# A change to a kernel

A Trainium2 kernel in raw Bass. Each change is traced through the code before it is run; then its result is given, and at the end why.

## The inputs

The reference program's inputs, by name, type and shape:

~~~text
x: float32 [32, 64, 1024]
itok_B_0_15: int32 [32]
condB_coeff: float32 [32]
mask_Bx4096x4096_ik1: int32 [32, 1024, 1024]
L0_cond_weights: float32 [16, 64, 64]
L0_cond2_W: float32 [1024, 1024]
L0_cond2_b: float32 [1024]
L0_ffn_w_int: int8 [1024, 1024]
L0_ffn_w_scale: float32 []
L0_ffn_bias: float32 [1024]
~~~

## The kernel

This version passes the check below. Parts that the changes do not touch are left out, as marked.

~~~python
from contextlib import ExitStack
import numpy as np
import concourse.bass as bass
from concourse import mybir
F32 = mybir.dt.float32
F32R = mybir.dt.float32r
BF16 = mybir.dt.bfloat16
I32 = mybir.dt.int32
I8 = mybir.dt.int8
U32 = mybir.dt.uint32
ALU = mybir.AluOpType
ACT = mybir.ActivationFunctionType
AX = mybir.AxisListType
P = 128
B, C, L = 32, 64, 1024
PAIRS = B * C // P
LAST = PAIRS - 1
HALF = L // 2
KC = L // P
QT = L // 4
TAU = QT + 2
TOPK = 6
NCOND = 16
MAGIC = 12582912.0
STEPS = 2 * KC
CHUNKS = PAIRS * STEPS
R = 10
LEAD = 2
ODD_STORED = tuple(range(3, LAST, 2))
EVEN_STORED = (4,)
LATE_STORED = (0, 1, 2)
LATE_TOP = LAST - 2
LATE_AT = {(8, 0): 2, (10, 0): 1, (12, 0): 0}
ON_CHIP = (6, 8, 10, 12, 14)
STORED = tuple(sorted(ODD_STORED + EVEN_STORED + LATE_STORED))
FWD_AT, EYE_AT, B2_AT, INV_AT = 0, QT, QT + P // 2, QT + P // 2 + KC
TABLE = INV_AT + TAU
ROW = L + B + 1
GAP = 104.0
KEEP = 0.8
HALVES = ((0, 0), (1, 0), (0, 1), (1, 1), (2, 0), (2, 1), (3, 0), (3, 1),
          (4, 0), (4, 1), (5, 0), (6, 0), (7, 0), (5, 1), (6, 1), (7, 1))
LOW_DONE = HALVES.index((7, 0))
DVE_STEPS = (1, 3, 4, 12, 13, 15)
DVE_FIRST = (1, 3, 5, 13, 15)
SIGNS_AHEAD = 4
POOL_WEIGHTS = 2
def bf16_words(a):
    bits = np.ascontiguousarray(a, dtype=np.float32).view(np.uint32)
    half = ((bits + 0x7FFF + ((bits >> 16) & 1)) >> 16).astype(np.uint16)
    return np.ascontiguousarray(half).view(np.int32)
def screen_tables():
    t = np.arange(QT) + 0.5
    k = 2 * np.arange(QT) + 1
    w = 2 * np.pi / L
    fwd = np.cos(w * np.outer(t, k)).reshape(2, P, QT).transpose(1, 0, 2).reshape(P, 2 * QT)
    inv = np.zeros((P, 2, TAU))
    inv[:, :, :QT + 1] = (2 / L * np.cos(w * np.outer(k, np.arange(QT + 1)))).reshape(2, P, QT + 1).transpose(1, 0, 2)
    return bf16_words(fwd), bf16_words(inv.reshape(P, 2 * TAU)), np.eye(P, dtype=np.float32)
def wait(eng, sem, value):
    if value > 0:
        eng.wait_ge(sem, value)
def by_dve(t):
    return (t - LEAD) % STEPS in (DVE_STEPS if t >= STEPS + LEAD else DVE_FIRST)
def dve_signs(t):
    return sum(by_dve(u) for u in range(t + 1))
def act_signs(t):
    return sum(not by_dve(u) for u in range(t + 1))
def linear_halves(p, s):
    if p == LAST - 1 and s >= 5:
        return [(p, h) for h in ((0, 1), (2,), (3, 4), (5,), (6, 7), (8,), (9, 10), (11,), (12, 13), (14,), (15,))[s - 5]]
    if s >= 5:
        return [(p, s - 5)]
    if s < 4 and p > 0:
        return [(p - 1, h) for h in ((11,), (12,), (13,), (14, 15))[s]]
    return []
LAST_HALVES = {1: (0,), 2: (1,), 3: (2, 3), 4: (4,), 5: (5, 6), 6: (7,), 7: (8, 9), 8: (10,), 9: (11, 12), 10: (13,),
               11: (14, 15)}
LAST_PARTS = (slice(0, HALF), slice(HALF, HALF + QT), slice(HALF + QT, L))
def rows_of(b):
    return slice(C * b, C * b + C)
def adaln_attn_ffn(nc, x_in, itok, mask, cond_w, w2t, wqt, consts, tables, t_eye, out):
# ... lines 83 to 85 left out
    x1_dram = nc.dram_tensor("x1_scratch", (PAIRS, P, L), F32, kind="Internal").ap()
    with ExitStack() as ctx:
        place = {}
        def sb(name, shape, dt):
            place[name] = -(-nc.sbuf_base // 32) * 32
            return ctx.enter_context(nc.sbuf_tensor(name, shape, dt))
        def over(earlier, name, shape, dt, skip=0):
            return nc.alloc_sbuf_tensor_at(name, shape, dt, offset=place[earlier] + skip)
        def ps(name, shape):
            return ctx.enter_context(nc.psum_tensor(name, shape, F32))
        def sem(name):
            return ctx.enter_context(nc.semaphore(name))
        w_hi, w_lo = sb("w_hi", [P, KC, L], F32R), sb("w_lo", [P, KC, L], F32R)
        w_raw = over("w_lo", "w_raw", [P, KC, L], F32)
        h2t = sb("h2t", [P, PAIRS, KC, P], F32)
        ring = sb("ring", [P, R, L], F32R)
# ... lines 102 to 104 left out
        x_odd = sb("x_odd", [P, L], F32)
        x_keep = [sb(f"x_keep{i}", [P, L], F32) for i in range(len(ON_CHIP))]
        y = over("h2t", "y", [P, L], F32, LAST * 4 * L)
        front = (LAST - 1) * 4 * L
        bias_row = sb("bias_row", [P, L], F32)
        eye = sb("eye", [P, P], F32)
        cond = [sb(f"cond{q}", [P, P], F32) for q in range(2)]
        const = sb("const", [P, B + 1], F32)
        tok = sb("tok", [1, B], I32)
        table = sb("table", [P, TABLE], I32)
        fwd = table[:, FWD_AT:FWD_AT + QT].bitcast(BF16).rearrange("p (c q) -> p c q", c=2)
        eye16 = table[:, EYE_AT:EYE_AT + P // 2].bitcast(BF16)
        bias2 = table[:, B2_AT:B2_AT + KC].bitcast(F32)
        inv = table[:, INV_AT:INV_AT + TAU].bitcast(BF16).rearrange("p (c q) -> p c q", c=2)
        ones = sb("ones", [P, 1], BF16)
        odd = over("h2t", "odd", [P, HALF], F32, front)
        fold = over("h2t", "fold", [P, QT], BF16, front + 2048)
        folded_t = over("h2t", "folded_t", [P, 2, P], BF16, front + 2560)
        power_t = over("h2t", "power_t", [P, 2, P], BF16, front + 3072)
        other, gap = sb("other", [P, 1], F32), sb("gap", [P, 1], F32)
        clear = sb("clear", [P, 1], BF16)
        flag = sb("flag", [1, 1], I32)
# ... lines 127 to 129 left out
        exp_sum = sb("exp_sum", [P, 1], F32)
        prob = sb("prob", [P, 8], F32)
        lag = sb("lag", [P, 8], U32)
        part_sum = sb("part_sum", [P, 2], F32)
        bit_u = over("h2t", "bit_u", [P, 10, 8], U32, front)
        bit, bit_not = (over("h2t", name, [P, 10, 8], F32, front + at) for name, at in (("bit", 320), ("bit_not", 640)))
        spare = [over(f"xs{q}", f"spare{q}", [P, 2, L], F32) for q in range(2)]
        amax_cols = sb("amax_cols", [P, PAIRS + 2], F32)
        both_rows = sb("both_rows", [P, C], F32)
# ... lines 139 to 142 left out
                ["amax", "amax_all", "zero", "rest", "quot", "xsc", "inv_scale", "both32"]))
        both = over("scalars", "both", [P, 1], BF16, 32 * 8)
        x_late = [over("h2t", f"x_late{i}", [P, L], F32, (LATE_TOP - i) * 4 * L) for i in range(len(LATE_STORED))]
        warm = over("h2t", "warm", [P, HALF], BF16, 8 * 4 * L)
        row = over("h2t", "row", [1, ROW], F32, 10 * 4 * L)
        ones_row = over("h2t", "ones_row", [1, P], F32, 9 * 4 * L)
        w_words = [over("h2t", "w_words0", [P, KC // 2, L // 4], I32, LAST * 4 * L),
                   over("bias_row", "w_words1", [P, KC // 2, L // 4], I32)]
        w_bf_a = over("xs0", "w_bf_a", [P, KC // 2, L], BF16)
        w_bf_b = over("w_lo", "w_bf_b", [P, KC // 2, L], BF16, 6 * 4 * L)
        q8 = over("ring", "q8", [P, 2, KC, P], BF16)
# ... lines 154 to 158 left out
        dif = [ps(f"dif{q}", [P, 2, HALF]) for q in range(2)]
        lin = ps("lin", [P, 2, HALF])
        ab = ps("ab", [P, 2, HALF])
        prod = [dif[0], dif[1], lin, ab]
        def last_part(j):
            return (ab[:, 0, :], ab[:, 1, 0:QT], dif[0][:, 0, 0:QT])[j]
        def quarters(bank):
            return ab[:, bank, :].rearrange("p (k r) -> p k r", k=4)
        def w_bf(k):
            return w_bf_a[:, k, :] if k < KC // 2 else w_bf_b[:, k - KC // 2, :]
        def w_i8(k):
            return w_words[k // (KC // 2)][:].bitcast(I8)[:, k % (KC // 2), :]
        def x_of(pair):
            if pair in LATE_STORED:
                return x_late[LATE_STORED.index(pair)]
            if pair % 2 == 0:
                return x_keep[ON_CHIP.index(pair) if pair in ON_CHIP else 0]
            return x_odd
        def h2_of(pair):
            return h2t[:, pair].rearrange("p k r -> p (k r)")
        def x1_of(pair):
            return back[:, STORED.index(pair), :] if pair in STORED else x_of(pair)[:]
        tok_in, table_in, eye_in, row_in = map(sem, ["tok_in", "table_in", "eye_in", "row_in"])
        x_in_s = [sem("x_in0"), sem("x_in1")]
        cond_in = [sem("cond_in0"), sem("cond_in1")]
        w_in = [sem(f"w_in{k}") for k in range(KC)]
        mask_in = [sem(f"mask_in{i}") for i in range(R // 2)]
        odd_stored, even_stored = sem("odd_stored"), sem("even_stored")
        late_stored = [sem(f"late_stored{i}") for i in range(len(LATE_STORED))]
        wq_in = [sem("wq_in0"), sem("wq_in1")]
        x1_back = [sem(f"x1_back{i}") for i in range(len(STORED))]
        stored = [sem(f"stored{i}") for i in range(4)]
        row_mm, y_mm, dt_mm, f_mm, corr_mm, flag_mm, xt_mm, ht_mm = map(
            sem, ["row_mm", "y_mm", "dt_mm", "f_mm", "corr_mm", "flag_mm", "xt_mm", "ht_mm"])
        sign_used, lin_first, lin_low, lin_mm = map(sem, ["sign_used", "lin_first", "lin_low", "lin_mm"])
# ... lines 194 to 199 left out
        warm_sb, odd_sb, fold_sb, other_sb, gap_sb, clear_sb, flag_sb, top_sb, x1_sb, xb_sb, general = map(
            sem, ["warm_sb", "odd_sb", "fold_sb", "other_sb", "gap_sb", "clear_sb", "flag_sb", "top_sb", "x1_sb",
                  "xb_sb", "general"])
        xt_lo_sb, dve_sign, s_sb, h2_sb, ht_sb, amax_sb, w_lo_sb = map(
            sem, ["xt_lo_sb", "dve_sign", "s_sb", "h2_sb", "ht_sb", "amax_sb", "w_lo_sb"])
        rows_sb, before_last_sb, last_dif_dve, wq_dve, amax_row_sb, sc_sb, scales = map(
            sem, ["rows_sb", "before_last_sb", "last_dif_dve", "wq_dve", "amax_row_sb", "sc_sb", "scales"])
# ... lines 207 to 209 left out
            sem, ["pool_const", "ones_sb", "w_hi_pool", "zero_rows", "amax_all_sb"])
        def high_done(k):
            return (w_hi_pool, k + 1) if k < POOL_WEIGHTS else (w_hi_act, k + 1 - POOL_WEIGHTS)
        block = ctx.enter_context(nc.Block())
        @block.sync
        def _(sp):
            def load_mask(u):
                wait(sp, sign_used, 2 * u + 2 - R)
                i = 2 * u % R
                sp.dma_start(ring_i[:, i:i + 2, :], mask_units[u]).then_inc(mask_in[u % (R // 2)], 16)
            def load_cond(pair, b):
                v = sp.value_load(tok[0:1, 2 * pair + b:2 * pair + b + 1], min_val=0, max_val=NCOND - 1)
                if b == 0:
                    wait(sp, y_mm, pair - 1)
                sp.dma_start(cond[pair % 2][rows_of(b), rows_of(b)], cond_w[v]).then_inc(cond_in[pair % 2], 16)
            def load_w(k):
                sp.dma_start(w_raw[:, k, :], w2t[:, k, :]).then_inc(w_in[k], 16)
            sp.dma_start(tok[:], itok.rearrange("(a n) -> a n", a=1)).then_inc(tok_in, 16)
            sp.wait_ge(tok_in, 16)
            sp.wait_ge(pool_const, 2)
            load_cond(0, 0)
            load_mask(0)
            load_cond(1, 0)
            load_cond(1, 1)
            load_w(0)
            load_w(1)
            load_mask(1)
            load_mask(2)
            load_w(2)
            load_mask(3)
            load_w(3)
            load_mask(4)
            for p in range(PAIRS):
                n, m = p + 1, p + 2
                for s in range(STEPS):
                    t = STEPS * p + s + R
                    if t < CHUNKS and s % 2 == 1:
                        load_mask(t // 2)
                    if p == 0 and s in (1, 3, 5, 7):
                        load_w(4 + s // 2)
                    if s == 2 and m < PAIRS:
                        load_cond(m, 0)
                    if s == 4 and m < PAIRS:
                        load_cond(m, 1)
                    if s == 11 and p == PAIRS - 2:
                        sp.wait_ge(x1_sb, PAIRS)
                        sp.dma_start(w_words[0][:], wqt[:, 0:KC // 2, :]).then_inc(wq_in[0], 16)
                    if s == 1 and p == LAST:
                        sp.wait_ge(xb_sb, PAIRS)
                        sp.dma_start(w_words[1][:], wqt[:, KC // 2:KC, :]).then_inc(wq_in[1], 16)
            sp.wait_ge(last_lin, 2)
            sp.wait_ge(odd_stored, 16 * len(ODD_STORED))
            sp.wait_ge(even_stored, 16 * len(EVEN_STORED))
            for i in range(len(LATE_STORED)):
                sp.wait_ge(late_stored[i], 16)
            for i, pair in enumerate(STORED):
                sp.dma_start(back[:, i, :], x1_dram[pair]).then_inc(x1_back[i], 16)
            for pair in range(PAIRS - 1):
                sp.wait_ge(res_sb, pair + 1)
                sp.dma_start(out_rows[pair], x1_of(pair)).then_inc(stored[pair % 4], 16)
            for j, cols in enumerate(LAST_PARTS):
                sp.wait_ge(last_res, j + 1)
                sp.dma_start(out_rows[LAST][:, cols], x1_of(LAST)[:, cols]).then_inc(stored[3], 16)
            for i in range(4):
                sp.wait_ge(stored[i], 16 * (PAIRS // 4 + (len(LAST_PARTS) - 1) * (i == 3)))
        @block.tensor
        def _(pe):
            def keep_warm(count, dst, data):
                for _ in range(count):
                    pe.matmul(dst, data[:, 0:P], data, start=True, stop=True)
            def cond_y(m, dst=ab):
                pe.wait_ge(x_in_s[m % 2], 16 * (m // 2 + 1))
                pe.wait_ge(cond_in[m % 2], 32 * (m // 2 + 1))
                if m > 1:
                    pe.wait_ge(xt_hi_sb, 2 * m)
                    pe.wait_ge(xt_lo_sb, 2 * m)
                for i in range(2):
                    mm = pe.matmul(dst[:, i, :], cond[m % 2][:], x_of(m)[:, i * HALF:(i + 1) * HALF], start=True, stop=True)
                mm.then_inc(y_mm, 1)
            def fold_transposed(n):
                pe.wait_ge(fold_sb, n + 1)
                pe.wait_ge(y_sb, n + 1)
                for c in range(2):
                    mm = pe.matmul(quarters(0)[:, c, :], fold[:, c * P:(c + 1) * P], eye16[:], start=True, stop=True)
                mm.then_inc(dt_mm, 1)
            def spectrum(n):
                pe.wait_ge(dt_sb, n + 1)
                for j in range(2):
                    for c in range(2):
                        mm = pe.matmul(quarters(1)[:, j, :], fwd[:, c, j * P:(j + 1) * P], folded_t[:, c, :],
                                       start=(c == 0), stop=(c == 1))
                mm.then_inc(f_mm, 1)
            def odd_correlation(n):
                pe.wait_ge(sq_sb, n + 1)
                for j in range(2):
                    mm = pe.matmul(ab[:, 0, 0:TAU], power_t[:, j, :], inv[:, j, :], start=(j == 0), stop=(j == 1))
                mm.then_inc(corr_mm, 1)
            def count_clear(n):
                pe.wait_ge(clear_sb, n + 1)
                pe.matmul(ab[0:1, 0, 0:1], clear[:], ones[:], start=True, stop=True).then_inc(flag_mm, 1)
            def transpose_x1(n):
                if n > 0:
                    pe.wait_ge(x1_sb, n + 1)
                if n > 0:
                    wait(pe, ht_sb, 2 * (n - 1))
                for half in range(2):
                    if n == 0:
                        pe.wait_ge(x1_half, half + 1)
                    for c in range(4):
                        k = 4 * half + c
                        mm = pe.transpose(quarters(half)[:, c, :], x_of(n)[:, 2 * P * (k // 2) + k % 2:2 * P * (k // 2 + 1):2], eye[:])
                    mm.then_inc(xt_mm, 1)
            def transpose_h2(o, half, bank):
                pe.wait_ge(h2_sb, 2 * o + 2)
                for c in range(4):
                    k = 4 * half + c
                    mm = pe.transpose(quarters(bank)[:, c, :], h2t[:, o, k, :], eye[:])
                mm.then_inc(ht_mm, 1)
# ... lines 328 to 347 left out
            def last_difference():
                for c in range(KC):
                    lhs = xs[LAST % 2][:, c, 2:4, :].rearrange("p a r -> p (a r)")
                    mm = pe.matmul(dif[1][:, 1, :], lhs, ring[:, (CHUNKS - KC + c) % R, HALF:L],
                                   start=(c == 0), stop=(c == KC - 1))
                mm.then_inc(last_sum, 1)
# ... lines 354 to 389 left out
            def linear_at(p, s):
                if p == LAST:
                    for h in LAST_HALVES.get(s, ()):
                        last_linear(h)
                else:
                    for pair, h in linear_halves(p, s):
                        linear(pair, h)
            def spread_row():
                pe.wait_ge(ones_sb, 2)
                pe.wait_ge(row_in, 16)
                pe.matmul(dif[0][:, 1, 0:B + 1], ones_row[:], row[:, L:ROW], start=True, stop=True).then_inc(row_mm, 1)
                for i in range(2):
                    mm = pe.matmul(dif[1][:, i, :], ones_row[:], row[:, i * HALF:(i + 1) * HALF], start=True, stop=True)
                mm.then_inc(row_mm, 1)
# ... lines 404 to 448 left out
                    mm = pe.transpose(quarters(half)[:, c, :], h2t[:, LAST, 4 * half + c, :], eye[:])
                mm.then_inc(ht_mm, 1)
            last_difference()
            bf16_row = table[:, FWD_AT:FWD_AT + QT].bitcast(BF16)
            pe.wait_ge(s_sb, B - 1)
            pe.wait_ge(rows_sb, 2)
            for half in range(2):
                pe.wait_ge((last_dif_act, last_dif_dve)[half], 1)
                for k in range(4 * half, 4 * half + 4):
                    mm = pe.matmul(lin[:, half, (k % 4) * C:(k % 4 + 1) * C], last_dif[:, k * P:(k + 1) * P],
                                   both_rows[:], start=True, stop=True)
                mm.then_inc(last_t, 1)
            keep_warm(20, dif[0][:, 0, :], bf16_row)
            pe.wait_ge(wq_dve, 4)
            pe.wait_ge(wq_act, 4)
            for pair in range(PAIRS):
# ... lines 465 to 474 left out
                pe.wait_ge(q_sb, pair)
                wait(pe, acc_sb, pair - 3)
                if pair == LAST:
                    for j, cols in enumerate(LAST_PARTS):
# ... lines 479 to 490 left out
        def _(act):
            def evac_y(m, src=ab):
                act.wait_ge(y_mm, m + 1)
                wait(act, x1_sb, m)
                nc.scalar.activation(y[:].rearrange("p (n c) -> p n c", n=2), src[:], ACT.Copy).then_inc(y_sb, 1)
            def evac_folded(n):
                act.wait_ge(dt_mm, n + 1)
                wait(act, f_mm, n)
                nc.scalar.activation(folded_t[:], quarters(0)[:, 0:2, :], ACT.Copy).then_inc(dt_sb, 1)
            def squares(n):
                act.wait_ge(f_mm, n + 1)
                wait(act, corr_mm, n)
                nc.scalar.activation(power_t[:], quarters(1)[:, 0:2, :], ACT.Square).then_inc(sq_sb, 1)
            def exponentials(n):
                act.wait_ge(top_sb, n + 1)
                nc.scalar.activation(expo[:, 0:TOPK], top[:, 0:TOPK], ACT.Exp, bias=neg_top[:, 0:1],
                                     accum_out=exp_sum[:, 0:1]).then_inc(exp_sb, 1)
            def xt_high(n):
                wait(act, lin_mm, n - 1)
                for half in range(2):
                    act.wait_ge(xt_mm, 2 * n + half + 1)
                    nc.scalar.activation(xs[n % 2][:, 4 * half:4 * half + 4, 0:4:3, :],
                                         quarters(half).rearrange("p k (a r) -> p k a r", a=2), ACT.Copy)\
                        .then_inc(xt_hi_sb, 1)
            def side_by_side(p, half):
                if half == 0:
                    wait(act, lin_first, p)
                else:
                    wait(act, lin_mm, p)
                ks = slice(4 * half, 4 * half + 4)
                act.wait_ge(xt_hi_sb, 2 * p + half + 1)
                nc.scalar.activation(xw[:, ks, :].rearrange("p k (a r) -> p k a r", a=2), xs[p % 2][:, ks, 0:4:3, :],
                                     ACT.Copy).then_inc(xw_sb, 1)
            def convert(t):
                if t < CHUNKS and not by_dve(t):
                    act.wait_ge(mask_in[t // 2 % (R // 2)], 16 * (t // R + 1))
                    nc.scalar.activation(ring[:, t % R, :], ring_i[:, t % R, :], ACT.Copy, scale=2.0, bias=-1.0)\
                        .then_inc(act_sign, 1)
            def scaled_other_part(b):
                act.wait_ge(sign_used, KC * b + KC)
                r, other_rows = rows_of(b % 2), rows_of(1 - b % 2)
                if 0 <= LATE_TOP - b // 2 < len(LATE_STORED):
                    act.wait_ge(late_stored[LATE_TOP - b // 2], 16)
                if b == 2 * LAST - 2:
                    act.wait_ge(x1_sb, PAIRS)
                if b == 2 * LAST:
                    act.wait_ge(wq_dve, KC // 2)
                nc.scalar.activation(h2_of(b // 2)[r, :].rearrange("p (n c) -> p n c", n=2), dif[b % 2][other_rows],
                                     ACT.Copy, scale=const[other_rows, b:b + 1]).then_inc(dif_sb, 1)
            def integer_weights(k):
                act.wait_ge(wq_in[k // (KC // 2)], 16)
                nc.scalar.activation(w_bf(k), w_i8(k), ACT.Copy).then_inc(wq_act, 1)
            def weights_high(k):
                act.wait_ge(w_in[k], 16)
                nc.scalar.activation(w_hi[:, k, :], w_raw[:, k, :], ACT.Copy).then_inc(w_hi_act, 1)
            def load_x(pair):
                if pair % 2 == 1:
                    wait(act, odd_stored, 16 * (pair // 2 - 1))
                elif pair - 2 in EVEN_STORED:
                    act.wait_ge(even_stored, 16 * (EVEN_STORED.index(pair - 2) + 1))
                act.dma_start(x_of(pair)[:], x_rows[pair]).then_inc(x_in_s[pair % 2], 16)
            def store_odd(n):
                act.wait_ge(xb_sb, n + 1)
                act.dma_start(x1_dram[n], x_of(n)[:]).then_inc(odd_stored, 16)
            def store_even(n):
                act.wait_ge(xb_sb, n + 1)
                act.dma_start(x1_dram[n], x_of(n)[:]).then_inc(even_stored, 16)
            def store_late(i):
                act.wait_ge(xb_sb, LATE_STORED[i] + 1)
                act.dma_start(x1_dram[LATE_STORED[i]], x_late[i][:]).then_inc(late_stored[i], 16)
            load_x(0)
            act.dma_start(table[:], tables).then_inc(table_in, 16)
            act.dma_start(row[:], consts).then_inc(row_in, 16)
            act.dma_start(eye[:], t_eye).then_inc(eye_in, 16)
            act.wait_ge(tok_in, 16)
# ... lines 566 to 568 left out
            load_x(1)
            act.wait_ge(y_mm, 1)
            nc.scalar.activation(y[:, HALF:L], ab[:, 1, :], ACT.Copy).then_inc(y_half, 1)
            act.wait_ge(odd_sb, 1)
            nc.scalar.activation(y[:, 0:HALF], ab[:, 0, :], ACT.Copy).then_inc(y_sb, 1)
            evac_folded(0)
            squares(0)
            act.wait_ge(row_mm, 1)
            nc.scalar.activation(const[:], dif[0][:, 1, 0:B + 1], ACT.Copy).then_inc(const_sb, 1)
            convert(0)
            act.wait_ge(row_mm, 2)
            nc.scalar.activation(bias_row[:].rearrange("p (n c) -> p n c", n=2), dif[1][:], ACT.Copy).then_inc(bias_sb, 1)
            convert(2)
            load_x(2)
# ... lines 583 to 586 left out
            for p in range(PAIRS):
                o, n, m = p - 1, p + 1, p + 2
                for s in range(STEPS):
# ... lines 590 to 606 left out
                        evac_y(m)
                    if s == 15 and n in ODD_STORED:
                        store_odd(n)
                    if s == 15 and n in EVEN_STORED:
                        store_even(n)
                    if (p, s) in LATE_AT:
                        store_late(LATE_AT[p, s])
                    if p == 0 and s in (15,):
# ... lines 615 to 626 left out
                    if p == LAST and s in (12, 13, 14):
                        act.wait_ge(last_lin, 2)
                        integer_weights(s - 8)
            act.wait_ge(sign_used, CHUNKS)
            nc.scalar.activation(last_dif[:, 0:HALF], dif[1][:, 0, :], ACT.Copy).then_inc(last_dif_act, 1)
            integer_weights(7)
# ... lines 633 to 646 left out
            def evac(pair):
                act.wait_ge(mm_done, pair + 1)
                wait(act, scaled_sb, pair - 1)
                nc.scalar.activation(acc[:, pair % 2, :].rearrange("p (n c) -> p n c", n=2), prod[pair % 4][:],
                                     ACT.Copy).then_inc(acc_sb, 1)
# ... lines 652 to 662 left out
        def _(dve):
            def folds(m):
                wait(dve, dt_mm, m)
                if m == 0:
                    dve.wait_ge(y_half, 1)
                    first, last = ab[:, 0, :], y[:, HALF:L]
                else:
                    dve.wait_ge(y_sb, m + 1)
                    first, last = y[:, 0:HALF], y[:, HALF:L]
                nc.vector.tensor_tensor(odd[:], first, last, ALU.subtract).then_inc(odd_sb, 1)
                dve.wait_ge(odd_sb, m + 1)
                first, last = odd[:, 0:QT], odd[:, HALF - 1:QT - 1:-1]
                nc.vector.tensor_tensor(fold[:], first, last, ALU.subtract).then_inc(fold_sb, 1)
            def screen(n):
                dve.wait_ge(corr_mm, n + 1)
                nc.vector.tensor_reduce(other[:], ab[:, 0, 1:QT + 1], AX.X, ALU.max, apply_absolute_value=True)\
                    .then_inc(other_sb, 1)
                dve.wait_ge(other_sb, n + 1)
                nc.vector.scalar_tensor_tensor(out=gap[:], in0=ab[:, 0, 0:1], scalar=KEEP, in1=other[:],
                                               op0=ALU.mult, op1=ALU.subtract).then_inc(gap_sb, 1)
                dve.wait_ge(gap_sb, n + 1)
                nc.vector.tensor_scalar(clear[:], gap[:], GAP, None, ALU.is_ge).then_inc(clear_sb, 1)
            def whole_softmax(n):
# ... lines 686 to 688 left out
                def step(ins):
                    done[0] += 1
                    ins.then_inc(general, 1)
                    return done[0]
                def again():
                    dve.sem_clear(general)
                    done[0] = 0
                wait(dve, exp_sb, n)
                step(nc.vector.tensor_copy(turned[:, 0:HALF], yq[:, HALF:L]))
                step(nc.vector.tensor_copy(turned[:, HALF:L], yq[:, 0:HALF]))
                dve.wait_ge(general, 2)
                again()
                with dve.Fori(0, HALF + 1) as tau:
                    nc.vector.tensor_tensor(odd[:], yq[:, 0:HALF], yq[:, bass.ds(tau, HALF)], ALU.mult)\
                        .then_inc(general, 1)
                    dve.wait_ge(general, 1)
                    nc.vector.tensor_reduce(part_sum[:, 0:1], odd[:], AX.X, ALU.add).then_inc(general, 1)
                    dve.wait_ge(general, 2)
                    nc.vector.tensor_tensor(odd[:], turned[:, 0:HALF], turned[:, bass.ds(tau, HALF)], ALU.mult)\
                        .then_inc(general, 1)
                    dve.wait_ge(general, 3)
                    nc.vector.tensor_reduce(part_sum[:, 1:2], odd[:], AX.X, ALU.add).then_inc(general, 1)
                    dve.wait_ge(general, 4)
                    nc.vector.tensor_tensor(corr[:, bass.ds(tau, 1)], part_sum[:, 0:1], part_sum[:, 1:2], ALU.add)\
                        .then_inc(general, 1)
                    dve.wait_ge(general, 5)
                    dve.sem_clear(general)
                step(nc.vector.tensor_copy(corr[:, HALF + 1:L], corr[:, HALF - 1:0:-1]))
                dve.wait_ge(general, 1)
# ... lines 718 to 727 left out
                for j in range(10):
                    last = step(nc.vector.tensor_scalar(bit_u[:, j, :], lag[:], j, 1, ALU.logical_shift_right,
                                                        ALU.bitwise_and))
                dve.wait_ge(general, last)
                last = step(nc.vector.tensor_copy(bit[:], bit_u[:]))
                dve.wait_ge(general, last)
                last = step(nc.vector.tensor_scalar(bit_not[:], bit[:], -1.0, 1.0, ALU.mult, ALU.add))
                dve.wait_ge(general, last)
# ... lines 736 to 778 left out
            def xt_low(n):
                for half in range(2):
                    dve.wait_ge(xt_hi_sb, 2 * n + half + 1)
                    ks = slice(4 * half, 4 * half + 4)
                    nc.vector.tensor_tensor(xs[n % 2][:, ks, 1:3, :],
                                            quarters(half).rearrange("p k (a r) -> p k a r", a=2),
                                            xs[n % 2][:, ks, 0:4:3, :].bitcast(F32), ALU.subtract).then_inc(xt_lo_sb, 1)
            def add_bias(n):
                if n == 0:
                    dve.wait_ge(bias_sb, 1)
                dve.wait_ge(xt_mm, 2 * n + 2)
                nc.vector.tensor_tensor(x_of(n)[:], x_of(n)[:], bias_row[:], ALU.add).then_inc(xb_sb, 1)
            def convert(t):
                if t < CHUNKS and by_dve(t):
                    dve.wait_ge(mask_in[t // 2 % (R // 2)], 16 * (t // R + 1))
                    nc.vector.tensor_scalar(ring[:, t % R, :], ring_i[:, t % R, :], 2.0, -1.0, ALU.mult, ALU.add)\
                        .then_inc(dve_sign, 1)
            def both_parts(b):
                dve.wait_ge(dif_sb, b + 1)
                r = rows_of(b % 2)
                part = h2_of(b // 2)[r, :].rearrange("p (n c) -> p n c", n=2)
                nc.vector.scalar_tensor_tensor(out=part, in0=dif[b % 2][r], scalar=const[r, b:b + 1], in1=part,
                                               op0=ALU.mult, op1=ALU.add).then_inc(s_sb, 1)
            def add_linear(o, i):
                dve.wait_ge(s_sb, 2 * o + 2)
                dve.wait_ge((lin_low, lin_mm)[i], o + 1)
                cols = slice(i * HALF, (i + 1) * HALF)
                nc.vector.tensor_tensor(h2_of(o)[:, cols], lin[:, i, :], h2_of(o)[:, cols], ALU.add).then_inc(h2_sb, 1)
            def evac_h2(o, half, bank):
                dve.wait_ge(ht_mm, 2 * o + half + 1)
                ks = slice(4 * half, 4 * half + 4)
                nc.vector.tensor_tensor(h2t[:, o, ks, :], quarters(bank),
                                        bias2[:, ks].unsqueeze(2).broadcast_to([P, 4, P]), ALU.add).then_inc(ht_sb, 1)
            def abs_max(o):
                dve.wait_ge(ht_sb, 2 * o + 2)
                nc.vector.tensor_reduce(amax_cols[:, o:o + 1], h2t[:, o].rearrange("p k r -> p (k r)"), AX.X,
                                        ALU.max, apply_absolute_value=True).then_inc(amax_sb, 1)
            def abs_max_of(part, column):
                nc.vector.tensor_reduce(amax_cols[:, column:column + 1], part, AX.XY, ALU.max,
                                        apply_absolute_value=True).then_inc(amax_sb, 1)
            def add_last_linear(i):
                dve.wait_ge(last_lin, i + 1)
                dve.wait_ge(s_sb, B - 1)
                dve.wait_ge(zero_rows, 1)
                cols = slice(i * HALF, (i + 1) * HALF)
                part = (ab[:, 0, :], lin[:, 1, :])[i]
                nc.vector.tensor_tensor(h2_of(LAST)[:, cols], part, h2_of(LAST)[:, cols], ALU.add)\
                    .then_inc(before_last_sb, 1)
            def weights_low(k):
                dve.wait_ge(*high_done(k))
                nc.vector.tensor_tensor(w_lo[:, k, :], w_raw[:, k, :], w_hi[:, k, :].bitcast(F32), ALU.subtract)\
                    .then_inc(w_lo_sb, 1)
            def rows_of_last():
                nc.vector.tensor_tensor(both_rows[:], eye[:, 0:C], eye[:, C:P], ALU.add).then_inc(rows_sb, 1)
                dve.wait_ge(rows_sb, 1)
                nc.vector.tensor_scalar(both_rows[:], both_rows[:], const[:, B - 1:B], None, ALU.mult)\
                    .then_inc(rows_sb, 1)
            def integer_weights(k):
                dve.wait_ge(wq_in[k // (KC // 2)], 16)
                nc.vector.tensor_copy(w_bf(k), w_i8(k)).then_inc(wq_dve, 1)
            nc.vector.memset(warm[:], 1.0).then_inc(warm_sb, 1)
            nc.vector.memset(top[:], 0.0)
            nc.vector.memset(neg_top[:], 0.0)
# ... lines 842 to 849 left out
            convert(5)
            dve.wait_ge(const_sb, 1)
            dve.wait_ge(table_in, 16)
            dve.wait_ge(eye_in, 16)
            for p in range(PAIRS):
                o, n, m = p - 1, p + 1, p + 2
                for s in range(STEPS):
# ... lines 857 to 887 left out
                        abs_max(o)
                    if s == 12 and n < PAIRS:
                        xt_low(n)
                    if s == 13 and 1 < n < PAIRS:
                        add_bias(n)
                    if s == 15 and m < PAIRS:
                        folds(m)
# ... lines 895 to 902 left out
            dve.wait_ge(last_sum, 1)
            nc.vector.tensor_copy(last_dif[:, HALF:L], dif[1][:, 1, :]).then_inc(last_dif_dve, 1)
            for half in range(2):
                ks = slice(4 * half, 4 * half + 4)
# ... lines 907 to 931 left out
            def quantize(pair):
                b = pair % 2
                wait(dve, mm_done, pair - 1)
                if pair == 0:
                    src = h2t[:, 0].rearrange("p k r -> p (k r)")
                    for j in range(4):
                        cols = slice(j * QT, (j + 1) * QT)
                        part = rnd[:, 0, cols]
                        if j == 0:
                            nc.vector.tensor_scalar(part, src[:, cols], inv_scale[:, 0:1], MAGIC, ALU.mult, ALU.add)\
                                .then_inc(own_rnd, 1)
                            dve.wait_ge(own_rnd, 1)
                        else:
                            dve.wait_ge(first_rnd, j)
                        nc.vector.tensor_scalar(part, part, MAGIC + 127.0, MAGIC - 127.0, ALU.min, ALU.max)\
                            .then_inc(first_low, 1)
                        dve.wait_ge(first_low, j + 1)
                        nc.vector.tensor_scalar(q8[:, 0, 2 * j:2 * j + 2].rearrange("p k r -> p (k r)"), part,
                                                MAGIC, None, ALU.subtract).then_inc(first_q, 1)
                    nc.vector.tensor_tensor(both[:], xsc[:], const[:, B:B + 1], ALU.mult).then_inc(sc_sb, 1)
                    dve.wait_ge(sc_sb, 6)
                    nc.vector.tensor_copy(both32[:], both[:]).then_inc(sc_sb, 1)
                    dve.wait_ge(sc_sb, 7)
                    return
                dve.wait_ge(rnd_sb, pair)
                nc.vector.tensor_scalar(rnd[:, b, :], rnd[:, b, :], MAGIC + 127.0, MAGIC - 127.0, ALU.min, ALU.max)\
                    .then_inc(low_sb, 1)
                dve.wait_ge(low_sb, pair)
                nc.vector.tensor_scalar(q8[:, b].rearrange("p k r -> p (k r)"), rnd[:, b, :], MAGIC, None,
                                        ALU.subtract).then_inc(q_sb, 1)
            def finish(pair):
                b = pair % 2
                dve.wait_ge(acc_sb, pair + 1)
                wait(dve, res_sb, pair - 1)
                nc.vector.tensor_scalar(scaled[:, b, :], acc[:, b, :], both32[:, 0:1], None, ALU.mult)\
                    .then_inc(scaled_sb, 1)
                dve.wait_ge(scaled_sb, pair + 1)
                if pair in STORED:
                    dve.wait_ge(x1_back[STORED.index(pair)], 16)
                nc.vector.tensor_tensor(x1_of(pair), scaled[:, b, :], x1_of(pair), ALU.add).then_inc(res_sb, 1)
            for pair in range(PAIRS):
                quantize(pair)
                if pair >= 2:
                    finish(pair - 2)
            finish(PAIRS - 2)
            dve.wait_ge(res_sb, PAIRS - 2)
            for j, cols in enumerate(LAST_PARTS):
                dve.wait_ge(last_acc, j + 1)
# ... lines 980 to 985 left out
        def _(pool):
            for q in range(2):
                nc.gpsimd.memset(cond[q][:], 0.0).then_inc(pool_const, 1)
            nc.gpsimd.memset(ones_row[:], 1.0).then_inc(ones_sb, 1)
            nc.gpsimd.memset(ones[:], 1.0).then_inc(ones_sb, 1)
            nc.gpsimd.memset(magic[:], MAGIC)
            for k in range(POOL_WEIGHTS):
                pool.wait_ge(w_in[k], 16)
                nc.gpsimd.tensor_copy(w_hi[:, k, :], w_raw[:, k, :]).then_inc(w_hi_pool, 1)
            pool.wait_ge(wq_dve, KC // 2)
            nc.gpsimd.memset(h2_of(LAST)[C:P, :], 0.0).then_inc(zero_rows, 1)
            pool.wait_ge(amax_row_sb, 1)
            nc.gpsimd.partition_all_reduce(amax_all[:], amax[:], P, bass.bass_isa.ReduceOp.max).then_inc(amax_all_sb, 1)
def kernel(x, itok_B_0_15, condB_coeff, mask_Bx4096x4096_ik1, L0_cond_weights, L0_cond2_W, L0_cond2_b,
# ... lines 1000 to 1003 left out
    def rows_to_partitions(a):
        return np.ascontiguousarray(a.reshape(KC, P, L).transpose(1, 0, 2))
    def row_pairs_to_partitions(a):
        return np.ascontiguousarray(a.reshape(KC // 2, P, 2, L).transpose(1, 0, 2, 3).reshape(P, KC, L))
# ... lines 1008 to 1021 left out
    args = [nc.dram_tensor(f"in_{k}", a.shape, mybir.dt.from_np(a.dtype), kind="ExternalInput").ap()
            for k, a in arrays.items()]
    out = nc.dram_tensor("out", (B, C, L), F32, kind="ExternalOutput").ap()
# ... lines 1025 to 1028 left out
~~~

## The check

Each version is built for the chip and then run in the instruction-level simulator with its race detector on. The run must end, and the outputs must be finite and agree with the reference within bounds. A version can fail by a data race, a semaphore race, a deadlock, NaN or inf, wrong values, a read of memory that it has not written, or a refusal by the build. The simulator fills memory that was never written with NaN and refuses most reads of bytes that still belong to an earlier tile.

## Change 1, to the kernel above

~~~diff
--- before.py
+++ after.py
@@ -27,12 +27,11 @@
 R = 10
 LEAD = 2
 ODD_STORED = tuple(range(3, LAST, 2))
-EVEN_STORED = (4,)
-LATE_STORED = (0, 1, 2)
-LATE_TOP = LAST - 2
-LATE_AT = {(8, 0): 2, (10, 0): 1, (12, 0): 0}
-ON_CHIP = (6, 8, 10, 12, 14)
-STORED = tuple(sorted(ODD_STORED + EVEN_STORED + LATE_STORED))
+LATE_STORED = (0, 1)
+LATE_TOP = LAST - 3
+LATE_AT = {(9, 0): 1, (11, 0): 0}
+ON_CHIP = (2, 4, 6, 8, 10, 12, 14)
+STORED = tuple(sorted(ODD_STORED + LATE_STORED))
 FWD_AT, EYE_AT, B2_AT, INV_AT = 0, QT, QT + P // 2, QT + P // 2 + KC
 TABLE = INV_AT + TAU
 ROW = L + B + 1
@@ -106,21 +105,21 @@
         x_keep = [sb(f"x_keep{i}", [P, L], F32) for i in range(len(ON_CHIP))]
         y = over("h2t", "y", [P, L], F32, LAST * 4 * L)
         front = (LAST - 1) * 4 * L
-        bias_row = sb("bias_row", [P, L], F32)
+        bias_row = over("h2t", "bias_row", [P, L], F32, (LAST - 2) * 4 * L)
         eye = sb("eye", [P, P], F32)
         cond = [sb(f"cond{q}", [P, P], F32) for q in range(2)]
         const = sb("const", [P, B + 1], F32)
         tok = sb("tok", [1, B], I32)
-        table = sb("table", [P, TABLE], I32)
+        table = over("h2t", "table", [P, TABLE], I32, front)
         fwd = table[:, FWD_AT:FWD_AT + QT].bitcast(BF16).rearrange("p (c q) -> p c q", c=2)
         eye16 = table[:, EYE_AT:EYE_AT + P // 2].bitcast(BF16)
-        bias2 = table[:, B2_AT:B2_AT + KC].bitcast(F32)
+        bias2 = sb("bias2", [P, KC], F32)
         inv = table[:, INV_AT:INV_AT + TAU].bitcast(BF16).rearrange("p (c q) -> p c q", c=2)
         ones = sb("ones", [P, 1], BF16)
-        odd = over("h2t", "odd", [P, HALF], F32, front)
-        fold = over("h2t", "fold", [P, QT], BF16, front + 2048)
-        folded_t = over("h2t", "folded_t", [P, 2, P], BF16, front + 2560)
-        power_t = over("h2t", "power_t", [P, 2, P], BF16, front + 3072)
+        fold = over("h2t", "fold", [P, QT], BF16, front + 2368)
+        folded_t = over("h2t", "folded_t", [P, 2, P], BF16, front + 2880)
+        power_t = over("h2t", "power_t", [P, 2, P], BF16, front + 3392)
+        odd_back = over("h2t", "odd_back", [P, QT], F32, front + 2880)
         other, gap = sb("other", [P, 1], F32), sb("gap", [P, 1], F32)
         clear = sb("clear", [P, 1], BF16)
         flag = sb("flag", [1, 1], I32)
@@ -130,9 +129,10 @@
         exp_sum = sb("exp_sum", [P, 1], F32)
         prob = sb("prob", [P, 8], F32)
         lag = sb("lag", [P, 8], U32)
-        part_sum = sb("part_sum", [P, 2], F32)
-        bit_u = over("h2t", "bit_u", [P, 10, 8], U32, front)
-        bit, bit_not = (over("h2t", name, [P, 10, 8], F32, front + at) for name, at in (("bit", 320), ("bit_not", 640)))
+        part_sum = sb("part_sum", [P, 4], F32)
+        product = over("h2t", "product", [P, QT], F32, front + 2368)
+        bit_u = over("h2t", "bit_u", [P, 10, 8], U32, front + 2368)
+        bit, bit_not = (over("h2t", name, [P, 10, 8], F32, front + at) for name, at in (("bit", 2688), ("bit_not", 3008)))
         spare = [over(f"xs{q}", f"spare{q}", [P, 2, L], F32) for q in range(2)]
         amax_cols = sb("amax_cols", [P, PAIRS + 2], F32)
         both_rows = sb("both_rows", [P, C], F32)
@@ -147,7 +147,8 @@
         row = over("h2t", "row", [1, ROW], F32, 10 * 4 * L)
         ones_row = over("h2t", "ones_row", [1, P], F32, 9 * 4 * L)
         w_words = [over("h2t", "w_words0", [P, KC // 2, L // 4], I32, LAST * 4 * L),
-                   over("bias_row", "w_words1", [P, KC // 2, L // 4], I32)]
+                   over("ring", "w_words1", [P, KC // 2, L // 4], I32, (CHUNKS - KC - 2) % R * 4 * L)]
+        bias_late = over("ring", "bias_late", [P, L], F32, (CHUNKS - KC - 1) % R * 4 * L)
         w_bf_a = over("xs0", "w_bf_a", [P, KC // 2, L], BF16)
         w_bf_b = over("w_lo", "w_bf_b", [P, KC // 2, L], BF16, 6 * 4 * L)
         q8 = over("ring", "q8", [P, 2, KC, P], BF16)
@@ -162,6 +163,7 @@
         prod = [dif[0], dif[1], lin, ab]
         def last_part(j):
             return (ab[:, 0, :], ab[:, 1, 0:QT], dif[0][:, 0, 0:QT])[j]
+        odd_front = ab[:, 1, 0:QT]
         def quarters(bank):
             return ab[:, bank, :].rearrange("p (k r) -> p k r", k=4)
         def w_bf(k):
@@ -171,19 +173,19 @@
         def x_of(pair):
             if pair in LATE_STORED:
                 return x_late[LATE_STORED.index(pair)]
-            if pair % 2 == 0:
-                return x_keep[ON_CHIP.index(pair) if pair in ON_CHIP else 0]
-            return x_odd
+            return x_keep[ON_CHIP.index(pair)] if pair in ON_CHIP else x_odd
         def h2_of(pair):
             return h2t[:, pair].rearrange("p k r -> p (k r)")
         def x1_of(pair):
             return back[:, STORED.index(pair), :] if pair in STORED else x_of(pair)[:]
         tok_in, table_in, eye_in, row_in = map(sem, ["tok_in", "table_in", "eye_in", "row_in"])
+        bias2_sb = sem("bias2_sb")
         x_in_s = [sem("x_in0"), sem("x_in1")]
         cond_in = [sem("cond_in0"), sem("cond_in1")]
         w_in = [sem(f"w_in{k}") for k in range(KC)]
         mask_in = [sem(f"mask_in{i}") for i in range(R // 2)]
-        odd_stored, even_stored = sem("odd_stored"), sem("even_stored")
+        odd_stored = sem("odd_stored")
+        bias_late_in = sem("bias_late_in")
         late_stored = [sem(f"late_stored{i}") for i in range(len(LATE_STORED))]
         wq_in = [sem("wq_in0"), sem("wq_in1")]
         x1_back = [sem(f"x1_back{i}") for i in range(len(STORED))]
@@ -210,6 +212,7 @@
             sem, ["pool_const", "ones_sb", "w_hi_pool", "zero_rows", "amax_all_sb"])
         def high_done(k):
             return (w_hi_pool, k + 1) if k < POOL_WEIGHTS else (w_hi_act, k + 1 - POOL_WEIGHTS)
+        print("SBUF", nc.sbuf_base)
         block = ctx.enter_context(nc.Block())
         @block.sync
         def _(sp):
@@ -254,12 +257,13 @@
                     if s == 11 and p == PAIRS - 2:
                         sp.wait_ge(x1_sb, PAIRS)
                         sp.dma_start(w_words[0][:], wqt[:, 0:KC // 2, :]).then_inc(wq_in[0], 16)
-                    if s == 1 and p == LAST:
-                        sp.wait_ge(xb_sb, PAIRS)
+                    if s == 6 and p == LAST:
+                        sp.wait_ge(sign_used, CHUNKS - KC - 1)
                         sp.dma_start(w_words[1][:], wqt[:, KC // 2:KC, :]).then_inc(wq_in[1], 16)
+                        sp.wait_ge(sign_used, CHUNKS - KC)
+                        sp.dma_start(bias_late[:], consts[:, 0:L].broadcast_to([P, L])).then_inc(bias_late_in, 16)
             sp.wait_ge(last_lin, 2)
             sp.wait_ge(odd_stored, 16 * len(ODD_STORED))
-            sp.wait_ge(even_stored, 16 * len(EVEN_STORED))
             for i in range(len(LATE_STORED)):
                 sp.wait_ge(late_stored[i], 16)
             for i, pair in enumerate(STORED):
@@ -449,7 +453,6 @@
                     mm = pe.transpose(quarters(half)[:, c, :], h2t[:, LAST, 4 * half + c, :], eye[:])
                 mm.then_inc(ht_mm, 1)
             last_difference()
-            bf16_row = table[:, FWD_AT:FWD_AT + QT].bitcast(BF16)
             pe.wait_ge(s_sb, B - 1)
             pe.wait_ge(rows_sb, 2)
             for half in range(2):
@@ -458,7 +461,8 @@
                     mm = pe.matmul(lin[:, half, (k % 4) * C:(k % 4 + 1) * C], last_dif[:, k * P:(k + 1) * P],
                                    both_rows[:], start=True, stop=True)
                 mm.then_inc(last_t, 1)
-            keep_warm(20, dif[0][:, 0, :], bf16_row)
+            pe.wait_ge(wq_dve, 1)
+            keep_warm(20, dif[0][:, 0, :], w_bf(0)[:, 0:HALF])
             pe.wait_ge(wq_dve, 4)
             pe.wait_ge(wq_act, 4)
             for pair in range(PAIRS):
@@ -531,6 +535,8 @@
                 r, other_rows = rows_of(b % 2), rows_of(1 - b % 2)
                 if 0 <= LATE_TOP - b // 2 < len(LATE_STORED):
                     act.wait_ge(late_stored[LATE_TOP - b // 2], 16)
+                if b == 2 * (LAST - 2):
+                    act.wait_ge(xb_sb, LAST - 1)
                 if b == 2 * LAST - 2:
                     act.wait_ge(x1_sb, PAIRS)
                 if b == 2 * LAST:
@@ -544,17 +550,12 @@
                 act.wait_ge(w_in[k], 16)
                 nc.scalar.activation(w_hi[:, k, :], w_raw[:, k, :], ACT.Copy).then_inc(w_hi_act, 1)
             def load_x(pair):
-                if pair % 2 == 1:
-                    wait(act, odd_stored, 16 * (pair // 2 - 1))
-                elif pair - 2 in EVEN_STORED:
-                    act.wait_ge(even_stored, 16 * (EVEN_STORED.index(pair - 2) + 1))
+                if x_of(pair) is x_odd:
+                    wait(act, odd_stored, 16 * sum(o < pair for o in ODD_STORED))
                 act.dma_start(x_of(pair)[:], x_rows[pair]).then_inc(x_in_s[pair % 2], 16)
             def store_odd(n):
                 act.wait_ge(xb_sb, n + 1)
                 act.dma_start(x1_dram[n], x_of(n)[:]).then_inc(odd_stored, 16)
-            def store_even(n):
-                act.wait_ge(xb_sb, n + 1)
-                act.dma_start(x1_dram[n], x_of(n)[:]).then_inc(even_stored, 16)
             def store_late(i):
                 act.wait_ge(xb_sb, LATE_STORED[i] + 1)
                 act.dma_start(x1_dram[LATE_STORED[i]], x_late[i][:]).then_inc(late_stored[i], 16)
@@ -569,7 +570,7 @@
             load_x(1)
             act.wait_ge(y_mm, 1)
             nc.scalar.activation(y[:, HALF:L], ab[:, 1, :], ACT.Copy).then_inc(y_half, 1)
-            act.wait_ge(odd_sb, 1)
+            act.wait_ge(odd_sb, 2)
             nc.scalar.activation(y[:, 0:HALF], ab[:, 0, :], ACT.Copy).then_inc(y_sb, 1)
             evac_folded(0)
             squares(0)
@@ -607,8 +608,6 @@
                         evac_y(m)
                     if s == 15 and n in ODD_STORED:
                         store_odd(n)
-                    if s == 15 and n in EVEN_STORED:
-                        store_even(n)
                     if (p, s) in LATE_AT:
                         store_late(LATE_AT[p, s])
                     if p == 0 and s in (15,):
@@ -665,14 +664,16 @@
                 wait(dve, dt_mm, m)
                 if m == 0:
                     dve.wait_ge(y_half, 1)
-                    first, last = ab[:, 0, :], y[:, HALF:L]
+                    first = ab[:, 0, :]
                 else:
+                    dve.wait_ge(corr_mm, m)
                     dve.wait_ge(y_sb, m + 1)
-                    first, last = y[:, 0:HALF], y[:, HALF:L]
-                nc.vector.tensor_tensor(odd[:], first, last, ALU.subtract).then_inc(odd_sb, 1)
-                dve.wait_ge(odd_sb, m + 1)
-                first, last = odd[:, 0:QT], odd[:, HALF - 1:QT - 1:-1]
-                nc.vector.tensor_tensor(fold[:], first, last, ALU.subtract).then_inc(fold_sb, 1)
+                    first = y[:, 0:HALF]
+                nc.vector.tensor_tensor(odd_back[:], first[:, QT:HALF], y[:, HALF + QT:L], ALU.subtract)\
+                    .then_inc(odd_sb, 1)
+                nc.vector.tensor_tensor(odd_front, first[:, 0:QT], y[:, HALF:HALF + QT], ALU.subtract).then_inc(odd_sb, 1)
+                dve.wait_ge(odd_sb, 2 * m + 2)
+                nc.vector.tensor_tensor(fold[:], odd_front, odd_back[:, ::-1], ALU.subtract).then_inc(fold_sb, 1)
             def screen(n):
                 dve.wait_ge(corr_mm, n + 1)
                 nc.vector.tensor_reduce(other[:], ab[:, 0, 1:QT + 1], AX.X, ALU.max, apply_absolute_value=True)\
@@ -699,19 +700,15 @@
                 dve.wait_ge(general, 2)
                 again()
                 with dve.Fori(0, HALF + 1) as tau:
-                    nc.vector.tensor_tensor(odd[:], yq[:, 0:HALF], yq[:, bass.ds(tau, HALF)], ALU.mult)\
-                        .then_inc(general, 1)
-                    dve.wait_ge(general, 1)
-                    nc.vector.tensor_reduce(part_sum[:, 0:1], odd[:], AX.X, ALU.add).then_inc(general, 1)
-                    dve.wait_ge(general, 2)
-                    nc.vector.tensor_tensor(odd[:], turned[:, 0:HALF], turned[:, bass.ds(tau, HALF)], ALU.mult)\
-                        .then_inc(general, 1)
-                    dve.wait_ge(general, 3)
-                    nc.vector.tensor_reduce(part_sum[:, 1:2], odd[:], AX.X, ALU.add).then_inc(general, 1)
-                    dve.wait_ge(general, 4)
-                    nc.vector.tensor_tensor(corr[:, bass.ds(tau, 1)], part_sum[:, 0:1], part_sum[:, 1:2], ALU.add)\
-                        .then_inc(general, 1)
-                    dve.wait_ge(general, 5)
+                    for j, (base, at) in enumerate(((yq, 0), (yq, QT), (turned, 0), (turned, QT))):
+                        wait(dve, general, 2 * j)
+                        nc.vector.tensor_tensor(product[:], base[:, at:at + QT], base[:, bass.ds(tau + at, QT)], ALU.mult)\
+                            .then_inc(general, 1)
+                        dve.wait_ge(general, 2 * j + 1)
+                        nc.vector.tensor_reduce(part_sum[:, j:j + 1], product[:], AX.X, ALU.add).then_inc(general, 1)
+                    dve.wait_ge(general, 8)
+                    nc.vector.tensor_reduce(corr[:, bass.ds(tau, 1)], part_sum[:], AX.X, ALU.add).then_inc(general, 1)
+                    dve.wait_ge(general, 9)
                     dve.sem_clear(general)
                 step(nc.vector.tensor_copy(corr[:, HALF + 1:L], corr[:, HALF - 1:0:-1]))
                 dve.wait_ge(general, 1)
@@ -833,6 +830,9 @@
                 dve.wait_ge(rows_sb, 1)
                 nc.vector.tensor_scalar(both_rows[:], both_rows[:], const[:, B - 1:B], None, ALU.mult)\
                     .then_inc(rows_sb, 1)
+            def add_bias_late(pair):
+                dve.wait_ge(bias_late_in, 16)
+                nc.vector.tensor_tensor(x_of(pair)[:], x_of(pair)[:], bias_late[:], ALU.add).then_inc(xb_sb, 1)
             def integer_weights(k):
                 dve.wait_ge(wq_in[k // (KC // 2)], 16)
                 nc.vector.tensor_copy(w_bf(k), w_i8(k)).then_inc(wq_dve, 1)
@@ -850,6 +850,8 @@
             convert(5)
             dve.wait_ge(const_sb, 1)
             dve.wait_ge(table_in, 16)
+            nc.vector.tensor_copy(bias2[:], table[:, B2_AT:B2_AT + KC].bitcast(F32)).then_inc(bias2_sb, 1)
+            dve.wait_ge(bias2_sb, 1)
             dve.wait_ge(eye_in, 16)
             for p in range(PAIRS):
                 o, n, m = p - 1, p + 1, p + 2
@@ -888,7 +890,7 @@
                         abs_max(o)
                     if s == 12 and n < PAIRS:
                         xt_low(n)
-                    if s == 13 and 1 < n < PAIRS:
+                    if s == 13 and 1 < n < LAST - 1:
                         add_bias(n)
                     if s == 15 and m < PAIRS:
                         folds(m)
@@ -973,6 +975,9 @@
                 quantize(pair)
                 if pair >= 2:
                     finish(pair - 2)
+                if pair in (5, 9):
+                    add_bias_late({5: LAST - 1, 9: LAST}[pair])
+            dve.wait_ge(xb_sb, PAIRS)
             finish(PAIRS - 2)
             dve.wait_ge(res_sb, PAIRS - 2)
             for j, cols in enumerate(LAST_PARTS):
~~~

### Trace

1. Hunks in order.
 - Constants: `EVEN_STORED` goes, `LATE_STORED=(0,1)`, `LATE_TOP=12`, `ON_CHIP` has 7 pairs, `STORED` falls from 10 to 8.
 - `bias_row` moves to h2t slot 13 and `table` to slot 14 (`front`). `bias2` becomes a real tensor. `odd` goes; `fold`, `folded_t` and `power_t` shift, and `odd_back` overlays the last two.
 - `part_sum` has 4 columns; `product` is new, and `bit_u`, `bit` and `bit_not` move.
 - `w_words1` and new `bias_late` lie in ring slots. `odd_front` is `ab[:, 1, 0:QT]` in PSUM.
 - `x_of`, semaphores, a print.
 - SP: later `w_words1` load, a `bias_late` load, no `even_stored` wait.
 - PE: `keep_warm` reads `w_bf(0)`.
 - ACT: a wait on `xb_sb` at b=26, new `load_x` wait, `odd_sb` 2.
 - DVE: `folds`, the `whole_softmax` loop, `bias2` copy, `add_bias` limited to n<14, `add_bias_late` for 14 and 15.

2. Space. Allocated: w_hi and w_lo 65536, h2t 65536, ring 40960, making 172032. xs is 2*8192 (four groups of 64 fp32, eight chunks, matching `spare`), xw 4096, x_odd 4096, x_keep 28672: 225280. eye 512, cond 1024, const 160, tok 128, bias2 32: 227136. Small columns, `amax_cols`, `both_rows` and the scalars add about 1.1 KB, giving about 228200. The partition holds 229376. The old version was about 1.8 KB lower, already past the 208 KiB that remain after a DMA scratch, so no 16 KiB carveout applies. Some small names are left out; roughly 1.1 KB is left for any reserve.

3. `front` layout. TABLE = 256+64+8+258 = 586 words = 2344 bytes, below 2368. fold 2368–2880, folded_t to 3392, power_t to 3904; odd_back 2880–3904, within the 4096-byte slot. bit_u 2368–2688, bit to 3008, bit_not to 3328; product 2368–3392. Nothing touches the table.

4. Does something overwrite the table while PE still reads it? Slot 14 is first written by `scaled_other_part(28)`, after `act.wait_ge(x1_sb, PAIRS)`. x1 of pair 15 needs its correlation, the last reader of `inv`, after `fwd` and `eye16`. `bias2` is copied after `table_in` and guarded by `bias2_sb`; `evac_h2` then reads the copy. The late `bf16_row` read is removed.

5. Is `bias_row` intact for its last use? `add_bias` runs through n=13, at p=12, s=13, bringing `xb_sb` to 14. Slot 13 is first written at b=26, behind `act.wait_ge(xb_sb, LAST - 1)` = 14. x_late0 is slot 12 and x_late1 slot 11, so no overlap. Their stores, at p=11 and p=9, are awaited at b=24 and b=22 through `late_stored[LATE_TOP - b // 2]`.

6. `folds`, m=0. DVE waits `y_half`, so ACT has finished bank 1 of ab; it writes odd_back from bank 0 and y, then odd_front into bank 1 as fp32. At most one input is in PSUM. ACT's second half of y waits `odd_sb` 2, so bank 0 is not read by both engines. The fold waits `odd_sb` 2 and reads PSUM plus reversed SBUF. The value is odd[0:256] minus reversed odd[256:512], as before. PE writes bank 0 only after `fold_sb` and bank 1 only after `dt_sb`.

7. Middle trip, m=9 at p=7, s=15. `corr_mm` 9 means pair 8 has read power_t, and folded_t before it; `dt_mm` 9 frees fold. odd_sb goes 18 to 20 and the wait is 2*9+2 = 20. `evac_folded(9)` writes over odd_back only after `dt_mm` 10, which follows `fold_sb` 10. Last trip m=15: waits 15, 16 and 32, reachable.

8. Is another engine in ab bank 1 during a fold? `cond_y(m)` for m>1 waits for all `xt_hi` and `xt_lo`, and `y_sb` follows ACT's read of ab. `transpose_x1(n)` waits `ht_sb` 2(n-1), so h2 transposes of pair p-1 precede it. By `linear_halves` the lin of pair p ends at s=3 of the next trip, so its h2 transposes come later than `fold_transposed(m)` would need. For m=1, `cond_y` may use another destination, and the DVE place of `folds(1)` against `transpose_x1(0)` is left out; on either side of make_x1(0) through xt_low(0) it is safe, between them it is not. No printed line puts it between.

9. `whole_softmax` loop. general goes 0; j=0: 1, 2; j=1 waits 2; j=3 ends at 8; wait 8, the reduce of four columns gives 9, wait 9, clear. Largest window: tau=512, at=256, width 256 ends at 1024, in range. `product` is rewritten only after its reduce. The sum covers the same 1024 products. The overlaid fold and folded_t of that pair were consumed before the correlation.

10. Ring reuse. CHUNKS=256: 246%10=6 and 247%10=7. `last_difference` reads chunks 248–255, slots 8, 9, 0–5. SP waits `sign_used` 247 and 248 before writing slots 6 and 7, and no chunk 256 or 257 exists. ACT weights 4 to 7 wait `wq_in[1]`; SP's waits depend only on PE at chunks 246 and 247, earlier than any consumer, so no cycle appears.

11. Does a later overlay hit slot 7 before `add_bias_late` at pair 9? `q8` is 4096 bytes, slot 0. The definitions of ring overlays such as rnd, acc, scaled and last_dif are left out, so this stays open; no printed line places one on slot 7.

12. Late bias. `consts[:, 0:L]` is the row that `spread_row` spreads into bias_row; a DMA source may repeat. DVE waits `bias_late_in` 16, adds into x_keep[6] and x_odd, `xb_sb` reaches 16, waited before `finish(14)`. The transposes read x1 without bias, so lateness does not alter them. Pairs 14 and 15 are not in STORED, so no store needed the earlier bias.

13. `load_x`: pair 3 waits 0, pair 5 16, pair 15 96, equal to the old counts. Pairs 2 and 4 have their own x_keep, so dropping `even_stored` loses no guard. `back` needs 8 slots now.

14. `keep_warm`: ACT converts 4–7, so DVE's four are 0–3, and `wq_dve` 1 covers w_bf(0). The operands are finite int8 values as bf16 from 0 to 512 columns, and the conversions were already required by `scaled_other_part(30)`, so the wait cannot stall.

15. Weighing. No printed line shows a fault. The riskiest new access is odd_front in ab bank 1, closed by `y_sb` before it and `fold_sb`/`dt_sb` after it. What remains open is the unseen placement of folds(1), the unseen ring overlays and the thin space margin. The forecast is that the version passes.

Verdict before the run: it passes the check (chance of passing: 72 in 100).

### Result

The version failed with a data race.

~~~text
RaceCondition: Single-core race (core 0)
WRITE(x_late1_74) without proper synchronization with prior op WRITE(row_76) that updates row_in to 16, but this WRITE only waited on row_in >= 0. Both are SDMA packets (numbered per (queue, engine) ring, over the whole run, in the order their producers registered them): prior is packets on HWDGE queue of Activation (qActDynamicHW) engines 0 (#2 on engine 0); current is packets on HWDGE queue of Activation (qActDynamicHW) engines 0,1,2,3,4,5,6,7,8,9,10,11,12,13,14,15 (#5 on engine 0): same ring (engine 0), but no packet from #2 up to (not including) #5 carries DMB or WB, and a bit on the later [cut]
Prior Instruction I-3579 : ACT DMACopy out=[dt.float32@row_76_set:[[1057, 1], [1, 1057]]] in=[dt.float32@in_consts_set:[[1057, 1], [1, 1057]]] queue=qActDynamicHW mode=Copy oob_is_err=True cce_op=AluOpType.bypass single_packet=False ant_dge_precooked=True  update:S[row_in]+=16
Current Instruction I-3597 : ACT DMACopy out=[dt.float32@x_late1_74_set:[[1024, 128], [1, 1024]]] in=[dt.float32@in_x_set+131072:[[1024, 128], [1, 1024]]] queue=qActDynamicHW mode=Copy oob_is_err=True cce_op=AluOpType.bypass single_packet=False ant_dge_precooked=True  update:S[x_in1]+=16
~~~

## Trying a fix

The message sets the load of `row` against the later load of `x_late1` (`in_x+131072`, pair 1), both on the Activation queue; its last sentence is cut. `row` starts at 10*4096 = 40960 and holds ROW = 1057 words, 4228 bytes, so it ends at 45188. Slot 11 starts at 45056. The change set `LATE_TOP = LAST - 3`, which brings `x_late1` from slot 12 to slot 11, over the last 33 words of `row`. ACT issues `load_x(1)` before its first `row_mm` wait. Formerly slot 11 held pair 2, loaded after `row_mm` 2. A repair must separate the bytes. A wait before `load_x(1)` would delay that load, while starting `row` 256 bytes lower suffices. The printed overlays `x_late0`, `bias_row` and `table` stay within their slots.

~~~diff
--- before.py
+++ after.py
@@ -145,5 +145,5 @@
         x_late = [over("h2t", f"x_late{i}", [P, L], F32, (LATE_TOP - i) * 4 * L) for i in range(len(LATE_STORED))]
         warm = over("h2t", "warm", [P, HALF], BF16, 8 * 4 * L)
-        row = over("h2t", "row", [1, ROW], F32, 10 * 4 * L)
+        row = over("h2t", "row", [1, ROW], F32, 10 * 4 * L - 256)
         ones_row = over("h2t", "ones_row", [1, P], F32, 9 * 4 * L)
         w_words = [over("h2t", "w_words0", [P, KC // 2, L // 4], I32, LAST * 4 * L),
~~~

`row` now covers bytes 40704 to 44932 of h2t, above `ones_row`, which ends at 37376, and below slot 11 at 45056. Slot 9 is first written as h2t at b=18, long after both `row_mm` increments. No space is added and the start stays a multiple of 32. The remaining risk is a second fault that the early race hid: the left-out place of `folds(1)` against ab bank 1, or a left-out ring overlay on slot 6 or 7. Chance of passing: 77 in 100.

The patched version failed with a data race.

~~~text
RaceCondition: Single-core race (core 0)
WRITE(ab) without proper synchronization with prior op READ(ab) which is DVE instruction #16, but this WRITE is only synchronized with DVE instructions through #13.
Prior Instruction I-4746 : DVE TensorTensor wait:S[xt_hi_sb]>=2 out=[dt.float32r@xs0_set+1088:[[2048, 128], [256, 4], [1, 128]]] in=[dt.float32@ab_set+512:[[1024, 128], [1, 512]], dt.float32@xs0_set+1024:[[2048, 128], [256, 4], [192, 2], [1, 64]]] op=AluOpType.subtract  update:S[xt_lo_sb]++1
Current Instruction I-4753 : DVE TensorTensor out=[dt.float32@ab_set+512:[[1024, 128], [1, 256]]] in=[dt.float32@y_51_set:[[1024, 128], [1, 256]], dt.float32@y_51_set+512:[[1024, 128], [1, 256]]] op=AluOpType.subtract  update:S[odd_sb]++1
~~~

### A second try, on top of the first

The first fault is gone, since `row` and `x_late1` are no longer named; another that it hid now shows. The prior read is the second half of `xt_low(0)`: it reads ab at word 512, bank 1, after `xt_hi_sb` 2, and raises `xt_lo_sb`. The current write is the `odd_front` subtraction of `folds(1)`, 256 words at the same place, so DVE runs `folds(1)` after `xt_low(0)`. Its waits cover DVE only through #13, while the read is #16; program order on one engine is no completion. The change moved half of `odd` from SBUF to `ab[:, 1, 0:QT]`. For m > 1 `cond_y(m)` waits `xt_lo_sb` 2m and `y_sb` carries that on; for m=1 it skips the wait. Waiting in `folds` before the write supplies it without delaying PE.

~~~diff
--- before.py
+++ after.py
@@ -668,4 +668,5 @@
                 else:
                     dve.wait_ge(corr_mm, m)
+                    dve.wait_ge(xt_lo_sb, 2 * m)
                     dve.wait_ge(y_sb, m + 1)
                     first = y[:, 0:HALF]
~~~

At m=1 the wait asks for 2, the two increments of `xt_low(0)`, which the message shows ahead on DVE. At m=9 it asks for 18, from `xt_low(8)` at p=7, s=12, before `folds(9)` at s=15. At m=15 it asks for 30. Each count is already issued, so no deadlock follows, and later increments come after the wait. Left-out ring overlays on slots 6 and 7, and the late bias, remain untried and keep the risk real. Chance of passing: 77 in 100.

The patched version passed the check.

The last run confirms that both reported races are gone; it was not run on a chip. The patch cures both and gives up nothing of the change. For m > 1 the second wait repeats order that `y_sb` already carries. "without delaying PE" is too strong: PE waits for `fold_sb`, which now follows that wait. "A repair must separate the bytes." is too strong as well: a wait before `load_x(1)` for PE's read of the tail (`row_mm` 1) would also order the two, if PE reaches that read without needing pair 1, which left-out lines decide. No other printed place needs mending. The doubts about ring slots 6 and 7 were guesses at left-out lines.

## Why change 1 failed

The words that `row` and `x_late1` shared are `row[:, L:ROW]`, the values for `const`. Before the change `load_x(2)`, the first write over them, came after `act.wait_ge(row_mm, 2)`, when PE had read the whole row.

A chip is exposed too: the Trainium skill's DMA page states that two DMAs on the same engine are not ordered in their writes, and only the completion semaphore orders them. If x lands last and before PE reads, `const` takes x values; if the row lands last, pair 1's x is spoilt (not run). The deciding overlap comes from the code, the unordered pair from the message.

The second fault has its own rule, as the second message applies it: where a VectorE compute instruction overwrites what an earlier compute instruction on the same engine reads, a wait or an explicit drain has to cover that read's completion, directly or through other semaphores. Whether a chip would give wrong values there was not run. Before the change `folds` wrote only SBUF tiles, so it had no such write into ab.

The trace in hindsight. Step 5 went wrong: "x_late0 is slot 12 and x_late1 slot 11, so no overlap." It compared those slots only with `bias_row` in slot 13. No step checked the place of `row`, `ones_row` or `warm`, which already lay in h2t, though the size and place of `row` are printed. The ACT start then shows `act.dma_start(row[:], consts)`, a wait on `tok_in`, and `load_x(1)` before any `row_mm` wait.

Step 8 left the place of `folds(1)` open, but called it safe on either side of make_x1(0) through xt_low(0). The second message places it after `xt_low(0)`, and that side is not safe without a wait or an explicit drain that covers the completion of `xt_low(0)`'s read. Step 15 rightly ranked `odd_front` as risky, but held it "closed by `y_sb` before it". That holds for m > 1, where `cond_y` waits for `xt_lo_sb`; at m=1 the line `if m > 1:` skips that wait. Its sentence "No printed line shows a fault." is false too, since the lines behind the overlap of `row` and `x_late1` are printed.

To carry over. When an overlay moves to another slot of a shared buffer, compute the byte end of every neighbouring overlay, and check that the moved tile's first write is ordered after the last reader of any tail reaching into it. When a temporary moves into memory that its own engine also reads for another purpose, find the wait that covers that read's completion, and test it at the first trips, where a guard such as `if m > 1:` may skip it.
